# A change to a kernel

A Trainium2 kernel in raw Bass. Each change is traced through the code before it is run; then its result is given, and at the end why.

## The inputs

From the reference program:

~~~python
kernel_name = 'mk_adj_preln_d2_adj_r2_819f32'
~~~

The reference program's inputs, by name, type and shape:

~~~text
x: float32 [3327, 256]
adj: float32 [3327, 3327]
L0_gnn_W1: float32 [256, 64]
L0_gnn_W2: float32 [64, 64]
L0_gnn_W3: float32 [256, 64]
L0_gnn_U1: float32 [2, 256, 256]
L0_gnn_U2: float32 [2, 256, 256]
L0_gnn_U3: float32 [2, 256, 256]
L0_gnn_gamma: float32 [256]
L0_gnn_beta: float32 [256]
L1_gnn_weight: float32 [256, 256]
L1_gnn_bias: float32 [256]
L1_gnn_node_w: float32 [256, 1]
L1_gnn_edge_w: float32 [256, 256]
~~~

## The kernel

This version passes the check below. Parts that the changes do not touch are left out, as marked.

~~~python
from contextlib import ExitStack
import numpy as np
import concourse.bass as bass
from concourse import mybir
ALU = mybir.AluOpType
ACT = mybir.ActivationFunctionType
F32 = mybir.dt.float32
F16 = mybir.dt.float16
BF16 = mybir.dt.bfloat16
AX = mybir.AxisListType
P = 128
N = 3327
NT = -(-N // P)
NPAD = NT * P
D = 256
DA = 64
KC = D // P
HALF = NT // 2
CH = 512
NCH = -(-N // CH)
NPAIR = NT // 2
GRP = 4
NGRP = -(-NT // GRP)
EPS = 1e-5
P_NUC = 0.9
NEG_BIG = -9000000000000000.0
BISECT = 19
LOG_STEP = 8.0
LEAST = 0.9 * (1 - P_NUC) / N
HROW = D + 1
TRIPLES = -(-NT // 3)
BEATS = 2 * BISECT + 2
MARGIN = 2.0 ** -19
PIECES = (0, 7, 14, 20, 26)
NPIECE = len(PIECES) - 1
class Own:
    def __init__(self, eng, sem):
        self.eng, self.sem, self.base, self.n = eng, sem, 0, 0
    def start(self, base):
        self.base, self.n = base, 0
    def link(self, ins):
        self.n += 1
        ins.then_inc(self.sem, 1)
        self.eng.wait_ge(self.sem, self.base + self.n)
def chunk_width(c):
    return min(CH, N - c * CH)
def group_blocks(q):
    return range(GRP * q, min(GRP * q + GRP, NT))
def program(nc, x, adjT, adjR, W1T, W2, W3, U1, U2, U3, gamma, beta, weight, bias, node_w, edge_w, ident_in, out):
    with ExitStack() as ctx:
        def scratch(name, shape):
            return nc.dram_tensor(name, shape, F32, kind="Internal").ap()
        h_d = scratch("h_d", (NT, P, D))
        sx_d = [scratch(f"sx{s}_d", (NT, P, D * (s + 1))) for s in range(2)]
        xa_d = [scratch(f"xa{s}_d", (NT, P, D)) for s in range(2)]
        z_d = scratch("z_d", (NT, P, D))
        x1_d = scratch("x1_d", (P, NT, D))
        psum = [ctx.enter_context(nc.psum_tensor(f"bank{b}", [P, CH], F32)) for b in range(8)]
        def sb_in(stack):
            return lambda name, shape, dt: stack.enter_context(nc.sbuf_tensor(name, shape, dt))
        def sem(name):
            return ctx.enter_context(nc.semaphore(name))
        sb = sb_in(ctx)
        ident = sb("ident", [P, P], F32)
        rinv = sb("rinv", [P, NT], F32)
        cinv = sb("cinv", [P, NT], F32)
        rsum = sb("rsum", [P, NT], F32)
        csum = sb("csum", [P, NT], F32)
        def spread(stat):
            return stat.unsqueeze(2).to_broadcast([P, NT, D])
        def normalize(own, act_in, act_out, v, sq, mean, var, root, inv, tmp):
# ... lines 72 to 76 left out
            own.link(nc.vector.tensor_reduce(var[:], sq[:], AX.X, ALU.add))
            nc.vector.tensor_scalar(var[:], var[:], 1.0 / D, EPS, ALU.mult, ALU.add).then_inc(act_in, 1)
            own.eng.wait_ge(act_in, 2)
            own.eng.wait_ge(act_out, 2)
# ... lines 81 to 86 left out
        def square_and_root(act, act_in, act_out, v, sq, var, root):
            act.wait_ge(act_in, 1)
            nc.scalar.activation(sq[:], v[:], ACT.Square).then_inc(act_out, 1)
            act.wait_ge(act_in, 2)
            nc.scalar.activation(root[:], var[:], ACT.Sqrt).then_inc(act_out, 1)
        with ExitStack() as l0:
            sb0 = sb_in(l0)
            qs = sb0("qs", [P, NPAD], F16)
            kh2 = sb0("kh2", [P, NPAD], F16)
            kl2 = sb0("kl2", [P, NPAD], F16)
            wq2 = sb0("wq2", [P, KC, P], F32)
            wk2 = sb0("wk2", [P, KC, P], F32)
            with ExitStack() as s0:
                sbs = sb_in(s0)
                hb = sbs("hb", [P, NT, HROW], F32)
                phase_h(nc, sem, psum, sb_in, locals())
                layer_step(nc, sem, psum, sb_in, 0, qs, kh2, kl2, adjT, ident, hb, hb,
                           sx_d[0], xa_d[0], rsum, csum)
            with ExitStack() as s1:
                sbs = sb_in(s1)
                x2 = sbs("x2", [P, NT, 2 * D], F32)
                xab = sbs("xab", [P, NT, D], F32)
                phase_between(nc, sem, psum, sb_in, locals())
                layer_step(nc, sem, psum, sb_in, 1, qs, kh2, kl2, adjT, ident, x2, xab,
                           sx_d[1], xa_d[1], rsum, csum)
        with ExitStack() as l1:
            sb1 = sb_in(l1)
            hth = sb1("hth", [P, KC, NPAD], F16)
            htl = sb1("htl", [P, KC, NPAD], F16)
            sup = sb1("sup", [P, NT, 2 * D], F16)
            natt = sb1("natt", [P, NT], F32)
            phase_mid(nc, sem, psum, sb_in, locals())
            phase_edges(nc, sem, psum, sb_in, locals())
def phase_h(nc, sem, psum, sb_in, env):
    x, W1T, W2, W3, ident_in = env["x"], env["W1T"], env["W2"], env["W3"], env["ident_in"]
    ident, hb, h_d = env["ident"], env["hb"], env["h_d"]
    qs, kh2, kl2, wq2, wk2 = (env[n] for n in ("qs", "kh2", "kl2", "wq2", "wk2"))
    with ExitStack() as c:
        sb = sb_in(c)
# ... lines 126 to 132 left out
        loaded, consts, own_dve = sem("h_loaded"), sem("h_consts"), sem("h_own_dve")
# ... lines 134 to 140 left out
        def _(sp):
            sp.dma_start(xs[:], x).then_inc(loaded, 16)
            sp.dma_start(ident[:], ident_in).then_inc(loaded, 16)
            sp.dma_start(w1t[:], W1T).then_inc(loaded, 16)
            sp.dma_start(w2[:], W2).then_inc(loaded, 16)
            for half in range(2):
                sp.dma_start(wk2[:, :, half * DA:(half + 1) * DA],
                             W3.rearrange("(c p) n -> p c n", p=P)).then_inc(loaded, 16)
            with sp.Fori(0, NPAIR) as m:
                for u in range(2):
                    sp.wait_ge(h_ready, 2 * m + u + 1)
                    sp.dma_start(h_d[bass.ds(2 * m + u, 1)].rearrange("a p d -> p (a d)"), flat(hb[:, bass.ds(2 * m + u, 1), 0:D])).then_inc(h_stored, 16)
            sp.wait_ge(h_stored, 16 * NT)
        @block.vector
        def _(dve):
            own = Own(dve, own_dve)
            dve.wait_ge(loaded, 96)
            nc.vector.memset(hb[:, :, D:HROW], 1.0).then_inc(consts, 1)
            env["normalize"](own, var_ready, root_ready, xs, sq, mean, var, root, inv, tmp)
            base = own.n
            PER = 1
            with dve.Fori(0, NPAIR) as m:
                for u in range(2):
                    t = 2 * m + u
                    own.start(base + PER * t)
                    nc.vector.tensor_scalar(flat(hb[:, bass.ds(t, 1), 0:D]), flat(xs[:, bass.ds(t, 1), :]), 0.0, None,
                                            ALU.max).then_inc(h_ready, 1)
                    cols = bass.ds(t * P, P)
                    dve.wait_ge(k_high, t + 1)
                    nc.vector.tensor_tensor(kl2[:, cols], psum[2][:, 0:P], kh2[:, cols], ALU.subtract)
                    dve.wait_ge(q_high, t + 1)
                    own.link(nc.vector.tensor_tensor(qs[DA:P, cols], psum[3][DA:P, 0:P], q16[DA:P, 0, :], ALU.subtract))
                    nc.vector.tensor_copy(qs[0:DA, cols], q16[0:DA, 0, :]).then_inc(qk_taken, 1)
        @block.scalar
        def _(act):
            act.wait_ge(w12_done, 1)
            for half in range(2):
                nc.scalar.activation(wq2[:, :, half * DA:(half + 1) * DA],
                                     psum[0][:, 0:KC * DA].rearrange("p (c n) -> p c n", c=KC), ACT.Copy).then_inc(w12_ready, 1)
            env["square_and_root"](act, var_ready, root_ready, xs, sq, var, root)
            act.sem_inc(qk_taken, 1)
            with act.Fori(0, NPAIR) as m:
                for u in range(2):
                    t = 2 * m + u
                    act.wait_ge(xt_done, t + 1)
                    nc.scalar.activation(xT[:, u], psum[1][:, 0:D].rearrange("p (c n) -> p c n", c=KC), ACT.Copy).then_inc(xt_ready, 1)
                    act.wait_ge(qk_done, t + 1)
                    nc.scalar.activation(kh2[:, bass.ds(t * P, P)], psum[2][:, 0:P], ACT.Copy).then_inc(k_high, 1)
                    act.wait_ge(qk_taken, 1 + t)
                    nc.scalar.activation(q16[:, 0, :], psum[3][:, 0:P], ACT.Copy).then_inc(q_high, 1)
        @block.tensor
        def _(pe):
            pe.wait_ge(loaded, 96)
            for k in range(KC):
                last = nc.tensor.matmul(psum[0][:, k * DA:(k + 1) * DA], w1t[:, k * P:(k + 1) * P], w2[:], start=True, stop=True)
            last.then_inc(w12_done, 1)
            pe.wait_ge(w12_ready, 2)
            pe.sem_inc(xt_ready, 1)
            for m in range(NPAIR):
                for u in range(2):
                    t = 2 * m + u
                    pe.wait_ge(h_ready, t + 1)
                    pe.wait_ge(xt_ready, 1 + t)
                    for k in range(KC):
                        last = nc.tensor.transpose(psum[1][:, k * P:(k + 1) * P], hb[:, t, k * P:(k + 1) * P], ident[:])
                    last.then_inc(xt_done, 1)
                    pe.wait_ge(xt_ready, 1 + t + 1)
                    pe.wait_ge(qk_taken, 1 + t)
                    for w, bank in ((wk2, 2), (wq2, 3)):
                        for k in range(KC):
                            last = nc.tensor.matmul(psum[bank][:, 0:P], w[:, k, :], xT[:, u, k, :], start=(k == 0), stop=(k == KC - 1))
                    last.then_inc(qk_done, 1)
def due(b, start, stop, count):
    def before(x):
        return min(max(x - start, 0), stop - start) * count // (stop - start)
    return range(before(b), before(b + 1))
def roles(g):
    return [r for r in (0, 1, 2) if 3 * g + r < NT]
def load_order(g):
    return [r for r in (2, 0, 1) if r in roles(g)]
def home(g, r):
    return 3 * (g % 2) + (r + g // 2) % 3
def rate(it):
    if it + 1 < BISECT:
        up = 2.0 ** (LOG_STEP / 2 ** (it + 1))
        return up, 1.0 / up
    return 1.0 - MARGIN, 2.0 ** (-LOG_STEP / 2 ** it) * (1.0 - MARGIN)
def layer_step(nc, sem, psum, sb_in, s, qs, kh2, kl2, adjT, ident, s_op, a_op, sx_d, xa_d, rsum, csum):
    SW = D * (s + 1)
    SN = SW + (1 - s)
    tag = f"s{s}_"
    NSLAB = 2 if s else 4
    psL, psT, psA, psS = psum[0:2], psum[2:4], psum[4:6], psum[6:8]
    LOADS = [(g, r) for g in range(TRIPLES) for r in load_order(g)]
    DONE = [(g, r) for g in range(TRIPLES) for r in roles(g)]
    with ExitStack() as c:
        sb = sb_in(c)
        rows = sb(tag + "rows", [P, 6, NPAD], F32)
        dump = sb(tag + "dump", [P, N], BF16)
        adump = sb(tag + "adump", [P, N], BF16)
        slab = sb(tag + "slab", [P, NSLAB, 7, P], F32)
        wT = sb(tag + "wT", [P, 2, CH], F32)
        sx_out = sb(tag + "sx_out", [P, SW], F32)
        xa_out = sb(tag + "xa_out", [P, 2, D], F32)
        mx = sb(tag + "mx", [P, 6, NCH], F32)
        nb, Z, target, mid, hit, mass, kept, rk = (
            sb(tag + n, [P, 6], F32) for n in ("nb", "Z", "target", "mid", "hit", "mass", "kept", "rk"))
        cnt, gap, base, over, sgn, fac = (sb(tag + n, [P, 1], F32) for n in ("cnt", "gap", "base", "over", "sgn", "fac"))
        mean_rate = sb(tag + "mean_rate", [P, BISECT], F32)
        if s == 0:
            colacc = sb("colacc", [P, NT, P], F32)
        S = {n: sem(tag + n) for n in (
            "lg_done", "lg_free", "nb_ready", "exp_done", "w_ready", "rk_ready", "tr_done", "ev_done", "ax_done",
            "acc_free", "slab_used", "sa_free", "sx_stored", "col_done", "rows_zero", "rates", "a_eval", "a_begun", "a_base", "a_over", "a_sgn", "a_fac", "a_mid", "csum_done")}
        xa_stored = [sem(f"{tag}xa_stored{i}") for i in range(2)]
        slab_in = [sem(f"{tag}slab_in{i}") for i in range(NSLAB)]
        mass_done = [sem(f"{tag}mass{r}") for r in range(2)]
        begun, mid_ready, hit_ready = ([sem(f"{tag}{n}{r}") for r in range(2)] for n in ("begun", "mid", "hit"))
        def st(t, g, r):
            k = 3 * (g % 2) + r
            return t[:, k:k + 1]
        def row(g, r):
            return rows[:, home(g, r), 0:N]
        block = c.enter_context(nc.Block())
        @block.sync
        def _(sp):
            for i in range(NPIECE * NT):
                t, p = divmod(i, NPIECE)
                n = PIECES[p + 1] - PIECES[p]
                if i >= NSLAB:
                    sp.wait_ge(S["slab_used"], i - NSLAB + 1)
                    if s == 0:
                        sp.wait_ge(S["col_done"], i - NSLAB + 2)
                sp.dma_start(slab[:, i % NSLAB, 0:n, :], adjT[t, :, PIECES[p]:PIECES[p + 1], :]).then_inc(slab_in[i % NSLAB], 16)
        @block.gpsimd
        def _(pool):
            def column_sums(i):
                p = i % NPIECE
                part = colacc[:, PIECES[p]:PIECES[p + 1], :]
                pool.wait_ge(slab_in[i % NSLAB], 16 * (i // NSLAB + 1))
                pool.wait_ge(S["col_done"], max(i - NPIECE, 0) + 1 + (i >= NPIECE))
                nc.gpsimd.tensor_tensor(part, part, slab[:, i % NSLAB, 0:PIECES[p + 1] - PIECES[p], :], ALU.add).then_inc(S["col_done"], 1)
            if s == 0:
                nc.gpsimd.memset(colacc[:], 0.0).then_inc(S["col_done"], 1)
            for it in range(BISECT):
                up, down = rate(it)
                nc.gpsimd.memset(mean_rate[:, it:it + 1], (up + down) / 2 * (1.0 if it + 1 < BISECT else -1.0)).then_inc(S["rates"], 1)
            if s == 0:
                for i in range(NPIECE * NT):
                    column_sums(i)
        @block.scalar
        def _(act):
            def exponent(l):
                g, r = LOADS[l]
                act.wait_ge(S["nb_ready"], l + 1)
                nc.scalar.activation(row(g, r), row(g, r), ACT.Exp, bias=st(nb, g, r),
                                     accum_out=st(Z, g, r)).then_inc(S["exp_done"], 1)
            def begin(g):
                act.wait_ge(S["exp_done"], LOADS.index((g, 2)) + 1)
                nc.scalar.activation(st(target, g, 2), st(Z, g, 2), ACT.Copy, scale=2.0 * P_NUC).then_inc(S["a_begun"], 1)
                nc.scalar.activation(st(mid, g, 2), st(Z, g, 2), ACT.Copy, scale=-LEAST * 2.0 ** LOG_STEP).then_inc(S["a_begun"], 1)
                act.wait_ge(S["a_begun"], 2 * (g + 1))
            def sides(g, n):
                nc.scalar.activation(base[:], st(mid, g, 2), ACT.Identity, scale=float(N), bias=st(target, g, 2)).then_inc(S["a_base"], 1)
            def settle(g, it):
# ... lines 306 to 316 left out
                act.wait_ge(S["a_fac"], n + 1)
                nc.scalar.activation(st(mid, g, 2), st(mid, g, 2), ACT.Copy, scale=fac[:]).then_inc(S["a_mid"], 1)
                act.wait_ge(S["a_mid"], n + 1)
            def evacuate(n):
                w = P * len(group_blocks(n % NGRP))
                act.wait_ge(S["tr_done"], n + 1)
                if n >= 2:
                    act.wait_ge(S["ax_done"], n - 1)
                nc.scalar.activation(wT[:, n % 2, 0:w], psT[n % 2][:, 0:w], ACT.Copy).then_inc(S["ev_done"], 1)
            def attended(f):
                act.wait_ge(S["ax_done"], NGRP * (f + 1))
                act.wait_ge(S["rk_ready"], f + 1)
                if f >= 2:
                    act.wait_ge(xa_stored[f % 2], 16 * (f // 2))
                nc.scalar.activation(xa_out[:, f % 2], psA[f % 2][:, 0:D], ACT.Copy, scale=rk[:, f % 6:f % 6 + 1]).then_inc(S["acc_free"], 1)
                act.wait_ge(S["acc_free"], f + 1)
                g, r = DONE[f]
                act.dma_start(xa_d[3 * g + r], xa_out[:, f % 2]).then_inc(xa_stored[f % 2], 16)
            def swept(t):
                act.wait_ge(S["slab_used"], NPIECE * (t + 1))
                if t >= 1:
                    act.wait_ge(S["sx_stored"], 16 * t)
                if s == 0:
                    nc.scalar.activation(rsum[:, t:t + 1], psS[t % 2][:, D:D + 1], ACT.Copy)
                nc.scalar.activation(sx_out[:], psS[t % 2][:, 0:SW], ACT.Copy).then_inc(S["sa_free"], 1)
                act.wait_ge(S["sa_free"], t + 1)
                act.dma_start(sx_d[t], sx_out[:]).then_inc(S["sx_stored"], 16)
            def fill(g, b):
                if g >= 1:
                    quads = NGRP * len(roles(g - 1))
                    for n in due(b, 1, 1 + quads, quads):
                        evacuate(3 * NGRP * (g - 1) + n)
                    for n in due(b, 3, 3 + quads, quads):
                        if n % NGRP == NGRP - 1:
                            attended(3 * (g - 1) + n // NGRP)
                    if b == 2:
                        swept(3 * (g - 1) + len(roles(g - 1)) - 1)
                for k in due(b, 12, 32, 2):
                    if g < TRIPLES and k < len(roles(g)) - 1:
# ... lines 356 to 385 left out
        def _(dve):
# ... lines 387 to 396 left out
            def highest(l):
                g, r = LOADS[l]
                dve.wait_ge(S["lg_free"], NCH * (l + 1))
                nc.vector.tensor_reduce(st(nb, g, r), mx[:, home(g, r)], AX.X, ALU.max, negate=True).then_inc(S["nb_ready"], 1)
            def begin(g, r):
                dve.wait_ge(S["exp_done"], LOADS.index((g, r)) + 1)
                nc.vector.tensor_scalar(st(target, g, r), st(Z, g, r), P_NUC, None, ALU.mult).then_inc(begun[r], 1)
                nc.vector.tensor_scalar(st(mid, g, r), st(Z, g, r), LEAST * 2.0 ** LOG_STEP, None, ALU.mult).then_inc(begun[r], 1)
            def evaluate(g, it, r):
                n = BISECT * g + it
# ... lines 407 to 414 left out
            def judge(g, it, r):
                n = BISECT * g + it
                up, down = rate(it)
                dve.wait_ge(mass_done[r], n + 1)
                nc.vector.tensor_scalar(st(hit, g, r), st(mass, g, r), st(target, g, r), up - down, ALU.is_ge, ALU.mult).then_inc(hit_ready[r], 1)
            def move(g, it, r):
                n = BISECT * g + it
                dve.wait_ge(hit_ready[r], n + 1)
                nc.vector.tensor_scalar(st(mid, g, r), st(hit, g, r), rate(it)[1], st(mid, g, r), ALU.add, ALU.mult).then_inc(mid_ready[r], 1)
            def cut(g, r):
                f = 3 * g + r
# ... lines 426 to 432 left out
            def scale(f):
                dve.wait_ge(S["w_ready"], f + 1)
                if f >= 6:
                    dve.wait_ge(S["acc_free"], f - 5)
                nc.vector.reciprocal(rk[:, f % 6:f % 6 + 1], kept[:, f % 6:f % 6 + 1]).then_inc(S["rk_ready"], 1)
# ... lines 438 to 456 left out
                                scale(3 * (g - 1) + q)
                        if g + 1 < TRIPLES:
                            loads = len(roles(g + 1))
                            start = 35 - 9 * loads
                            for n in due(b - 1, start, 35, NCH * loads):
                                if n % NCH == NCH - 1:
                                    highest(3 * (g + 1) + n // NCH)
                            for n in due(b, start, 35, NCH * loads):
                                take(3 * NCH * (g + 1) + n)
                cut(g, 0)
                move(g, BISECT - 1, 1)
                cut(g, 1)
            for q in roles(TRIPLES - 1):
                scale(3 * (TRIPLES - 1) + q)
            if s == 0:
                dve.wait_ge(S["col_done"], 1 + NPIECE * NT)
                nc.vector.tensor_reduce(csum[:], colacc[:], AX.X, ALU.add).then_inc(S["csum_done"], 1)
                dve.wait_ge(S["csum_done"], 1)
        @block.tensor
        def _(pe):
            def logits(n):
                l, ch = divmod(n, NCH)
                g, r = LOADS[l]
                t = 3 * g + r
                w = chunk_width(ch)
                if n >= 2:
                    pe.wait_ge(S["lg_free"], n - 1)
                cols = slice(ch * CH, ch * CH + w)
                lhs = qs[:, t * P:(t + 1) * P]
                nc.tensor.matmul(psL[n % 2][:, 0:w], lhs, kh2[:, cols], start=True, stop=False)
                nc.tensor.matmul(psL[n % 2][:, 0:w], lhs, kl2[:, cols], start=False, stop=True).then_inc(S["lg_done"], 1)
            def sweep(i):
                t, p = divmod(i, NPIECE)
                acc = psS[t % 2][:, 0:SN]
                if p == 0:
                    if t >= 2:
                        pe.wait_ge(S["sa_free"], t - 1)
                    nc.tensor.matmul(acc, ident[:], s_op[:, t, 0:SN], start=True, stop=False)
                pe.wait_ge(slab_in[i % NSLAB], 16 * (i // NSLAB + 1))
                for j in range(PIECES[p], PIECES[p + 1]):
                    ins = nc.tensor.matmul(acc, slab[:, i % NSLAB, j - PIECES[p], :], s_op[:, j, 0:SN], start=False, stop=(j == NT - 1))
                ins.then_inc(S["slab_used"], 1)
            def transposes(n):
                f, q = divmod(n, NGRP)
                g, r = DONE[f]
                if q == 0:
                    pe.wait_ge(S["w_ready"], f + 1)
                if n >= 2:
                    pe.wait_ge(S["ev_done"], n - 1)
                for k, j in enumerate(group_blocks(q)):
                    ins = nc.tensor.transpose(psT[n % 2][:, k * P:(k + 1) * P], rows[:, home(g, r), j * P:(j + 1) * P], ident[:])
                ins.then_inc(S["tr_done"], 1)
            def attend(n):
                f, q = divmod(n, NGRP)
                if q == 0 and f >= 2:
                    pe.wait_ge(S["acc_free"], f - 1)
                pe.wait_ge(S["ev_done"], n + 1)
                for k, j in enumerate(group_blocks(q)):
                    ins = nc.tensor.matmul(psA[f % 2][:, 0:D], wT[:, n % 2, k * P:(k + 1) * P], a_op[:, j, 0:D],
                                           start=(j == 0), stop=(j == NT - 1))
                ins.then_inc(S["ax_done"], 1)
            pe.wait_ge(S["rows_zero"], 1)
            for n in range(3 * NCH):
# ... lines 520 to 536 left out
def phase_between(nc, sem, psum, sb_in, env):
    U1, U2, U3 = env["U1"], env["U2"], env["U3"]
    ident, x2, xab, h_d, z_d = (env[n] for n in ("ident", "x2", "xab", "h_d", "z_d"))
    sx_d, xa_d, rinv, cinv, rsum, csum = (env[n] for n in ("sx_d", "xa_d", "rinv", "cinv", "rsum", "csum"))
    qs, kh2, kl2, wq2, wk2 = (env[n] for n in ("qs", "kh2", "kl2", "wq2", "wk2"))
    with ExitStack() as c:
        sb = sb_in(c)
# ... lines 544 to 556 left out
        def _(sp):
            sp.dma_start(u12[:, :, 0:D], U1[0].rearrange("(c p) n -> p c n", p=P)).then_inc(loaded, 16)
            sp.dma_start(u12[:, :, D:2 * D], U2[0].rearrange("(c p) n -> p c n", p=P)).then_inc(loaded, 16)
            sp.dma_start(u3[:], U3[0].rearrange("(c p) n -> p c n", p=P)).then_inc(loaded, 16)
            with sp.Fori(0, NPAIR) as m:
                for u in range(2):
                    t = 2 * m + u
                    sp.wait_ge(z_ready, 1 + 2 * m)
                    for n, dram in enumerate((sx_d[0], xa_d[0], h_d)):
                        sp.dma_start(tin[:, u, n, :], dram[bass.ds(t, 1)].rearrange("a p d -> p (a d)")).then_inc(t_in[u], 16)
        @block.vector
        def _(dve):
            own = Own(dve, own_dve)
            own.link(nc.vector.tensor_scalar(csum[:], csum[:], 1.0, None, ALU.add))
            own.link(nc.vector.tensor_scalar(csum[:], csum[:], 1e-12, None, ALU.max))
            own.link(nc.vector.reciprocal(cinv[:], csum[:]))
            own.link(nc.vector.tensor_scalar(rsum[:], rsum[:], 1e-12, None, ALU.max))
            own.link(nc.vector.reciprocal(rinv[:], rsum[:]))
            PER = 5
            with dve.Fori(0, NPAIR) as m:
                for u in range(2):
                    t = 2 * m + u
                    own.start(5 + PER * t)
                    t1 = bass.ds(t, 1)
                    cols = bass.ds(t * P, P)
                    dve.wait_ge(t_in[u], 48 * (m + 1))
                    own.link(nc.vector.tensor_scalar(flat(x2[:, t1, 0:D]), tin[:, u, 0], rinv[:, t1], None, ALU.mult))
                    own.link(nc.vector.tensor_scalar(flat(x2[:, t1, D:2 * D]), tin[:, u, 0], cinv[:, t1], None, ALU.mult))
                    own.link(nc.vector.tensor_copy(flat(xab[:, t1, :]), tin[:, u, 1]))
                    dve.wait_ge(k_high, t + 1)
                    nc.vector.tensor_tensor(kl2[:, cols], psum[2][:, 0:P], kh2[:, cols], ALU.subtract)
                    dve.wait_ge(q_high, t + 1)
                    nc.vector.tensor_tensor(qs[DA:P, cols], psum[3][DA:P, 0:P], q16[DA:P, :], ALU.subtract)
                    nc.vector.tensor_copy(qs[0:DA, cols], q16[0:DA, :])
                    dve.wait_ge(uz_done, t + 1)
                    dve.wait_ge(z_stored, 16 + 16 * t)
                    own.link(nc.vector.tensor_tensor(z[:, u], psum[5][:, 0:D], tin[:, u, 2], ALU.add))
                    own.link(nc.vector.scalar_tensor_tensor(out=z[:, u], in0=psum[4][:, 0:D], scalar=rinv[:, t1], in1=z[:, u],
                                                            op0=ALU.mult, op1=ALU.add))
                    nc.vector.scalar_tensor_tensor(out=z[:, u], in0=psum[4][:, D:2 * D], scalar=cinv[:, t1], in1=z[:, u],
                                                   op0=ALU.mult, op1=ALU.add).then_inc(z_ready, 1)
                    dve.wait_ge(z_ready, 1 + t + 1)
        @block.scalar
        def _(act):
            with act.Fori(0, NPAIR) as m:
                for u in range(2):
                    t = 2 * m + u
                    act.wait_ge(xt_done, t + 1)
                    nc.scalar.activation(xT[:, u], psum[1][:].rearrange("p (c n) -> p c n", n=P), ACT.Copy).then_inc(xt_ready, 1)
                    act.wait_ge(qk_done, t + 1)
                    nc.scalar.activation(kh2[:, bass.ds(t * P, P)], psum[2][:, 0:P], ACT.Copy).then_inc(k_high, 1)
                    act.wait_ge(z_ready, 1 + t)
                    nc.scalar.activation(q16[:], psum[3][:, 0:P], ACT.Copy).then_inc(q_high, 1)
                    act.wait_ge(z_ready, 1 + t + 1)
                    act.dma_start(z_d[bass.ds(t, 1)].rearrange("a p d -> p (a d)"), z[:, u]).then_inc(z_stored, 16)
            act.wait_ge(z_stored, 16 + 16 * NT)
        @block.tensor
        def _(pe):
            pe.wait_ge(loaded, 48)
            pe.sem_inc(xt_ready, 1)
            pe.sem_inc(z_ready, 1)
            pe.sem_inc(z_stored, 16)
            with pe.Fori(0, NPAIR) as m:
                for u in range(2):
                    t = 2 * m + u
                    pe.wait_ge(t_in[u], 48 * (m + 1))
                    pe.wait_ge(xt_ready, 1 + t)
                    for n in range(2):
                        for k in range(KC):
                            b = n * KC + k
                            last = nc.tensor.transpose(psum[1][:, b * P:(b + 1) * P], tin[:, u, n, k * P:(k + 1) * P], ident[:])
                    last.then_inc(xt_done, 1)
                    pe.wait_ge(xt_ready, 1 + t + 1)
                    pe.wait_ge(z_ready, 1 + t)
                    for w, bank in ((wk2, 2), (wq2, 3)):
                        for k in range(KC):
                            last = nc.tensor.matmul(psum[bank][:, 0:P], w[:, k, :], xT[:, u, KC + k, :], start=(k == 0), stop=(k == KC - 1))
                    last.then_inc(qk_done, 1)
                    for k in range(KC):
                        nc.tensor.matmul(psum[4][:], xT[:, u, k, :], u12[:, k, :], start=(k == 0), stop=(k == KC - 1))
                    for k in range(KC):
                        last = nc.tensor.matmul(psum[5][:, 0:D], xT[:, u, KC + k, :], u3[:, k, :], start=(k == 0), stop=(k == KC - 1))
                    last.then_inc(uz_done, 1)
def flat(ap):
    return ap.rearrange("p a d -> p (a d)")
def phase_mid(nc, sem, psum, sb_in, env):
    U1, U2, U3 = env["U1"], env["U2"], env["U3"]
    ident, z_d, x1_d = env["ident"], env["z_d"], env["x1_d"]
    sx_d, xa_d, rinv, cinv = (env[n] for n in ("sx_d", "xa_d", "rinv", "cinv"))
    hth, htl, sup, natt = (env[n] for n in ("hth", "htl", "sup", "natt"))
    with ExitStack() as c:
        sb = sb_in(c)
# ... lines 649 to 676 left out
        def _(sp):
            def w2d(ap):
                return ap.rearrange("(c p) n -> p c n", p=P)
            sp.dma_start(u12[:, :, 0:D], w2d(U1[1])).then_inc(loaded, 16)
            sp.dma_start(u12[:, :, D:2 * D], w2d(U2[1])).then_inc(loaded, 16)
            sp.dma_start(u3[:], w2d(U3[1])).then_inc(loaded, 16)
            sp.dma_start(wt[:], w2d(env["weight"])).then_inc(loaded, 16)
            sp.dma_start(ew[:], w2d(env["edge_w"])).then_inc(loaded, 16)
            sp.dma_start(nw[:, :, 0], env["node_w"]).then_inc(loaded, 16)
            sp.dma_start(gam[:], env["gamma"]).then_inc(loaded, 16)
            sp.dma_start(bet[:], env["beta"]).then_inc(loaded, 16)
            sp.dma_start(xx[:], env["x"]).then_inc(loaded, 16)
            with sp.Fori(0, NPAIR) as m:
                for u in range(2):
                    t = 2 * m + u
                    sp.wait_ge(y_ready, 1 + 2 * m)
                    sp.dma_start(tin[:, u, 0:2, :].rearrange("p a d -> p (a d)"), flat(sx_d[1][bass.ds(t, 1)].rearrange("a p d -> p a d"))).then_inc(t_in[u], 16)
                    for n, dram in ((2, xa_d[1]), (3, z_d)):
                        sp.dma_start(tin[:, u, n, :], flat(dram[bass.ds(t, 1)].rearrange("a p d -> p a d"))).then_inc(t_in[u], 16)
            sp.wait_ge(x1_ready, 1)
            sp.dma_start(x1_d, xx[:]).then_inc(x1_stored, 16)
            sp.wait_ge(x1_stored, 16)
        @block.vector
        def _(dve):
            own = Own(dve, own_dve)
            dve.wait_ge(loaded, 144)
            with dve.Fori(0, NPAIR) as m:
                for u in range(2):
                    t = 2 * m + u
                    t1 = bass.ds(t, 1)
                    own.start(2 * t)
                    yt = flat(y[:, t1, :])
                    dve.wait_ge(t_in[u], 48 * (m + 1))
                    dve.wait_ge(uz_done, t + 1)
                    own.link(nc.vector.tensor_tensor(yt, psum[5][:, 0:D], tin[:, u, 3], ALU.add))
                    own.link(nc.vector.scalar_tensor_tensor(out=yt, in0=psum[4][:, 0:D], scalar=rinv[:, t1], in1=yt,
                                                            op0=ALU.mult, op1=ALU.add))
                    nc.vector.scalar_tensor_tensor(out=yt, in0=psum[4][:, D:2 * D], scalar=cinv[:, t1], in1=yt,
                                                   op0=ALU.mult, op1=ALU.add).then_inc(y_ready, 1)
            dve.wait_ge(y_ready, 1 + NT)
            own.start(2 * NT)
            env["normalize"](own, var_ready[0], root_ready[0], y, sq, mean, var, root, inv, tmp)
            wide = [P, NT, D]
            own.link(nc.vector.tensor_tensor(y[:], y[:], gam[:].unsqueeze(1).to_broadcast(wide), ALU.mult))
            own.link(nc.vector.tensor_tensor(y[:], y[:], bet[:].unsqueeze(1).to_broadcast(wide), ALU.add))
            nc.vector.tensor_tensor(xx[:], xx[:], y[:], ALU.add).then_inc(x1_ready, 1)
            dve.wait_ge(x1_ready, 1)
            own.link(nc.vector.tensor_copy(y[:], xx[:]))
            env["normalize"](own, var_ready[1], root_ready[1], y, sq, mean, var, root, inv, tmp)
            base = 2 * NT + own.n
            dve.sem_inc(ht_done, 1)
            with dve.Fori(0, NT) as t:
                t1 = bass.ds(t, 1)
                cols = bass.ds(t * P, P)
                dve.wait_ge(ht_done, 1 + t)
                nc.vector.tensor_scalar(h2[:], flat(y[:, t1, :]), 0.0, None, ALU.max).then_inc(h2_ready, 1)
                dve.wait_ge(hi_ready, 2 * (t + 1))
                nc.vector.tensor_tensor(htl[:, :, cols], psum[2][:, 0:D].rearrange("p (c n) -> p c n", c=KC), hth[:, :, cols], ALU.subtract)
                nc.vector.tensor_tensor(flat(sup[:, t1, D:2 * D]), psum[3][:, 0:D], flat(sup[:, t1, 0:D]), ALU.subtract)
                nc.vector.tensor_copy(natt_in[:, t1], psum[5][:, 0:1]).then_inc(pr_taken, 1)
            own.start(base)
            dve.wait_ge(na[0], 1)
            nc.vector.tensor_reduce(col[:, 0:1], natt[:], AX.X, ALU.max).then_inc(na[1], 1)
            dve.wait_ge(na[2], 1)
            nc.vector.tensor_scalar(col[:, 1:2], col[:, 1:2], -1.0, None, ALU.mult).then_inc(na[3], 1)
            dve.wait_ge(na[5], 1)
            own.link(nc.vector.reciprocal(col[:, 2:3], col[:, 3:4]))
            own.link(nc.vector.tensor_scalar(natt[:], natt[:], col[:, 2:3], None, ALU.mult))
        @block.gpsimd
        def _(pool):
            pool.wait_ge(pr_taken, 1 + NT)
            nc.gpsimd.affine_select(out=natt[:], in_=natt_in[:], pattern=[[-P, NT]], base=N - 1, channel_multiplier=-1,
                                    compare_op=ALU.is_ge, fill=-3e38).then_inc(na[0], 1)
            pool.wait_ge(na[1], 1)
            nc.gpsimd.partition_all_reduce(col[:, 1:2], col[:, 0:1], P, bass.bass_isa.ReduceOp.max).then_inc(na[2], 1)
            pool.wait_ge(na[4], 1)
            nc.gpsimd.partition_all_reduce(col[:, 3:4], col[:, 2:3], P, bass.bass_isa.ReduceOp.add).then_inc(na[5], 1)
        @block.scalar
        def _(act):
            with act.Fori(0, NT) as t:
                act.wait_ge(xt_done, t + 1)
                act.wait_ge(y_ready, 1 + t)
                nc.scalar.activation(xT[:, 0:4], psum[0][:].rearrange("p (c n) -> p c n", n=P), ACT.Copy)
                nc.scalar.activation(xT[:, 4:6], psum[1][:, 0:D].rearrange("p (c n) -> p c n", n=P), ACT.Copy).then_inc(xt_ready, 1)
            for n in range(2):
                env["square_and_root"](act, var_ready[n], root_ready[n], y, sq, var, root)
            with act.Fori(0, NT) as t:
                cols = bass.ds(t * P, P)
                act.wait_ge(ht_done, 1 + t + 1)
                nc.scalar.activation(hT[:], psum[1][:, 0:D].rearrange("p (c n) -> p c n", n=P), ACT.Copy).then_inc(ht_ready, 1)
                act.wait_ge(pr_done, t + 1)
                nc.scalar.activation(hth[:, :, cols], psum[2][:, 0:D].rearrange("p (c n) -> p c n", c=KC), ACT.Copy).then_inc(hi_ready, 1)
                nc.scalar.activation(flat(sup[:, bass.ds(t, 1), 0:D]), psum[3][:, 0:D], ACT.Copy).then_inc(hi_ready, 1)
            act.wait_ge(na[3], 1)
            nc.scalar.activation(natt[:], natt[:], ACT.Exp, bias=col[:, 1:2], accum_out=col[:, 2:3]).then_inc(na[4], 1)
        @block.tensor
        def _(pe):
            pe.wait_ge(loaded, 144)
            for semaphore in (xt_ready, y_ready, ht_ready, pr_taken):
                pe.sem_inc(semaphore, 1)
            with pe.Fori(0, NPAIR) as m:
                for u in range(2):
                    t = 2 * m + u
                    pe.wait_ge(t_in[u], 48 * (m + 1))
                    pe.wait_ge(xt_ready, 1 + t)
                    for n in range(3):
                        for k in range(KC):
                            b = n * KC + k
                            last = nc.tensor.transpose(psum[b // 4][:, (b % 4) * P:(b % 4 + 1) * P], tin[:, u, n, k * P:(k + 1) * P], ident[:])
                    last.then_inc(xt_done, 1)
                    pe.wait_ge(xt_ready, 1 + t + 1)
                    pe.wait_ge(y_ready, 1 + t)
                    for n in range(2):
                        for k in range(KC):
                            nc.tensor.matmul(psum[4][:, n * D:(n + 1) * D], xT[:, n * KC + k, :], u12[:, k, n * D:(n + 1) * D],
                                             start=(k == 0), stop=(k == KC - 1))
                    for k in range(KC):
                        last = nc.tensor.matmul(psum[5][:, 0:D], xT[:, 2 * KC + k, :], u3[:, k, :], start=(k == 0), stop=(k == KC - 1))
                    last.then_inc(uz_done, 1)
            with pe.Fori(0, NT) as t:
                pe.wait_ge(h2_ready, t + 1)
                pe.wait_ge(ht_ready, 1 + t)
                for k in range(KC):
                    last = nc.tensor.transpose(psum[1][:, k * P:(k + 1) * P], h2[:, k * P:(k + 1) * P], ident[:])
                last.then_inc(ht_done, 1)
                pe.wait_ge(ht_ready, 1 + t + 1)
                pe.wait_ge(pr_taken, 1 + t)
                for d in range(KC):
                    for k in range(KC):
                        nc.tensor.matmul(psum[2][:, d * P:(d + 1) * P], ew[:, k, d * P:(d + 1) * P], hT[:, k, :], start=(k == 0), stop=(k == KC - 1))
                for k in range(KC):
                    nc.tensor.matmul(psum[3][:, 0:D], hT[:, k, :], wt[:, k, :], start=(k == 0), stop=(k == KC - 1))
                for k in range(KC):
                    last = nc.tensor.matmul(psum[5][:, 0:1], hT[:, k, :], nw[:, k, :], start=(k == 0), stop=(k == KC - 1))
                last.then_inc(pr_done, 1)
def phase_edges(nc, sem, psum, sb_in, env):
    ident, adjR, x1_d, out = env["ident"], env["adjR"], env["x1_d"], env["out"]
    hth, htl, sup, natt = (env[n] for n in ("hth", "htl", "sup", "natt"))
    psL, psT, psA = psum[0:2], psum[2:4], psum[4:6]
    with ExitStack() as c:
        sb = sb_in(c)
# ... lines 818 to 828 left out
        S = {n: sem("e_" + n) for n in (
            "bias_in", "adj_in0", "adj_in1", "xr_in0", "xr_in1", "lg_done", "lg_free", "nb_ready", "exp_done", "w_ready",
            "tr_done", "hi_done", "lo_done", "ax_done", "out_ready", "out_stored0", "out_stored1", "own_dve", "zero", "pen_ready")}
        def tiles(eng, body):
            with eng.Fori(0, (NT - 2) // 2) as m:
                body(2 * m, m, 0, False)
                body(2 * m + 1, m, 1, False)
            body(NT - 2, NT // 2 - 1, 0, False)
            body(NT - 1, NT // 2 - 1, 1, True)
        block = c.enter_context(nc.Block())
        @block.sync
        def _(sp):
            def load(t, u):
                sp.dma_start(adj[:, u], flat(adjR[bass.ds(t, 1)].rearrange("a p d -> p a d"))).then_inc(S[f"adj_in{u}"], 16)
            def load_x(t, u):
                sp.dma_start(xr[:, u], flat(x1_d[:, bass.ds(t, 1), :])).then_inc(S[f"xr_in{u}"], 16)
            def store(t, u):
                sp.dma_start(flat(out[:, bass.ds(t, 1), :]), o[:, u]).then_inc(S[f"out_stored{u}"], 16)
            sp.dma_start(bias[:], env["bias"]).then_inc(S["bias_in"], 16)
            for t in range(2):
                load(t, t)
                load_x(t, t)
            with sp.Fori(1, NT // 2) as m:
                for u in range(2):
                    t = 2 * m + u
                    sp.wait_ge(S["w_ready"], t - 1)
                    load(t, u)
                    sp.wait_ge(S["out_ready"], t + 1)
                    load_x(t, u)
                    store(t - 2, u)
            for t in range(NT - 2, NT):
                sp.wait_ge(S["out_ready"], 2 + t + 1)
                store(t, t % 2)
            for u in range(2):
                sp.wait_ge(S[f"out_stored{u}"], 16 + 16 * (NT // 2))
        @block.gpsimd
        def _(pool):
            with pool.Fori(0, NT // 2) as m:
                for u in range(2):
                    t = 2 * m + u
                    pool.wait_ge(S["adj_in%d" % u], 16 * (m + 1))
                    pool.wait_ge(S["exp_done"], t + 1)
                    nc.gpsimd.tensor_tensor(em[:, u], em[:, u], adj[:, u], ALU.mult).then_inc(S["w_ready"], 1)
        @block.scalar
        def _(act):
            def exps(t, par):
                act.wait_ge(S["nb_ready"], t + 1)
                act.wait_ge(S["out_ready"], t + 1)
                nc.scalar.activation(em[:, par, 0:N], em[:, par, 0:N], ACT.Exp, bias=nb[:, par:par + 1],
                                     accum_out=den[:, par:par + 1]).then_inc(S["exp_done"], 1)
            def body(t, m, par, last):
                if not last:
                    exps(t + 1, 1 - par)
                for q in range(NGRP):
                    g = NGRP * t + q
                    b = (NGRP * par + q) % 2
                    w = P * len(group_blocks(q))
                    act.wait_ge(S["tr_done"], g + 1)
                    act.wait_ge(S["ax_done"], g + 1)
                    nc.scalar.activation(wh[:, b, 0:w], psT[b][:, 0:w], ACT.Copy).then_inc(S["hi_done"], 1)
            act.wait_ge(S["zero"], 1)
            exps(0, 0)
            tiles(act, body)
        @block.vector
        def _(dve):
            own = Own(dve, S["own_dve"])
            nc.vector.memset(em[:, :, N:NPAD], 0.0).then_inc(S["zero"], 1)
            PER = 3
            def penalty(t, par, m):
                dve.wait_ge(S[f"adj_in{par}"], 16 * (m + 1))
                if not isinstance(t, int):
                    dve.wait_ge(S["lg_done"], NCH * (t - 1))
                nc.vector.tensor_scalar(pen[:, par, 0:N], adj[:, par, 0:N], 0.0, NEG_BIG, ALU.is_le, ALU.mult).then_inc(S["pen_ready"], 1)
            def take(t, par):
                for ch in range(NCH):
                    b = (NCH * par + ch) % 2
                    w = chunk_width(ch)
                    dve.wait_ge(S["lg_done"], NCH * t + ch + 1)
                    nc.vector.tensor_scalar(em[:, par, ch * CH:ch * CH + w], psL[b][:, 0:w], 1.0, None, ALU.mult, ALU.max,
                                            accum_out=mx[:, par, ch:ch + 1]).then_inc(S["lg_free"], 1)
                dve.wait_ge(S["lg_free"], 2 + NCH * (t + 1))
                nc.vector.tensor_reduce(nb[:, par:par + 1], mx[:, par], AX.X, ALU.max, negate=True).then_inc(S["nb_ready"], 1)
            def body(t, m, par, last):
                own.start(1 + PER * t)
                if not last:
                    take(t + 1, 1 - par)
                for q in range(NGRP):
                    b = (NGRP * par + q) % 2
                    w = P * len(group_blocks(q))
                    dve.wait_ge(S["hi_done"], NGRP * t + q + 1)
                    nc.vector.tensor_tensor(wl[:, b, 0:w], psT[b][:, 0:w], wh[:, b, 0:w], ALU.subtract).then_inc(S["lo_done"], 1)
                if not isinstance(t, int):
                    penalty(t + 2, par, m + 1)
                own.link(nc.vector.reciprocal(fac[:, par:par + 1], den[:, par:par + 1]))
                own.link(nc.vector.tensor_tensor(fac[:, par:par + 1], fac[:, par:par + 1], natt[:, bass.ds(t, 1)], ALU.mult))
                dve.wait_ge(S[f"xr_in{par}"], 16 * m + 16)
                own.link(nc.vector.tensor_tensor(xr[:, par], xr[:, par], bias[:], ALU.add))
                dve.wait_ge(S[f"out_stored{par}"], 16 + 16 * m)
                dve.wait_ge(S["ax_done"], 2 + NGRP * (t + 1))
                nc.vector.scalar_tensor_tensor(out=o[:, par], in0=psA[par][:, 0:D], scalar=fac[:, par:par + 1], in1=xr[:, par],
                                               op0=ALU.mult, op1=ALU.add).then_inc(S["out_ready"], 1)
            dve.wait_ge(S["bias_in"], 16)
            for u in range(2):
                dve.sem_inc(S[f"out_stored{u}"], 16)
            own.start(0)
            own.link(nc.vector.tensor_copy(identb[:], ident[:]))
            for u in range(2):
                penalty(u, u, 0)
            take(0, 0)
            tiles(dve, body)
        @block.tensor
        def _(pe):
            def scores(t, par):
                rows = bass.ds(t * P, P)
                pe.wait_ge(S["pen_ready"], t + 1)
                for ch in range(NCH):
                    b = (NCH * par + ch) % 2
                    w = chunk_width(ch)
                    cols = slice(ch * CH, ch * CH + w)
                    pe.wait_ge(S["lg_free"], NCH * t + ch + 1)
                    n = 0
                    for lhs, rhs in ((hth, hth), (hth, htl), (htl, hth)):
                        for k in range(KC):
                            ins = nc.tensor.matmul(psL[b][:, 0:w], lhs[:, k, rows], rhs[:, k, cols], start=(n == 0), stop=False)
                            n += 1
                    ins = nc.tensor.matmul(psL[b][:, 0:w], identb[:], pen[:, par, cols], start=False, stop=True)
                    ins.then_inc(S["lg_done"], 1)
            def body(t, m, par, last):
                if not last:
                    scores(t + 1, 1 - par)
                pe.wait_ge(S["w_ready"], t + 1)
                for q in range(NGRP + 1):
                    if q < NGRP:
                        b = (NGRP * par + q) % 2
                        pe.wait_ge(S["lo_done"], NGRP * t + q + 1)
                        for n, j in enumerate(group_blocks(q)):
                            ins = nc.tensor.transpose(psT[b][:, n * P:(n + 1) * P], em[:, par, j * P:(j + 1) * P], ident[:])
                        ins.then_inc(S["tr_done"], 1)
                    if q >= 1:
                        b = (NGRP * par + q - 1) % 2
                        if q == 1:
                            pe.wait_ge(S["out_ready"], t + 1)
                        pe.wait_ge(S["lo_done"], 2 + NGRP * t + q)
                        acc = psA[par][:, 0:D]
                        for n, j in enumerate(group_blocks(q - 1)):
                            blk = slice(n * P, (n + 1) * P)
                            nc.tensor.matmul(acc, wh[:, b, blk], sup[:, j, 0:D], start=(j == 0), stop=False)
                            nc.tensor.matmul(acc, wh[:, b, blk], sup[:, j, D:2 * D], start=False, stop=False)
                            ins = nc.tensor.matmul(acc, wl[:, b, blk], sup[:, j, 0:D], start=False, stop=(j == NT - 1))
                        ins.then_inc(S["ax_done"], 1)
            pe.wait_ge(S["zero"], 1)
            for n in ("lg_free", "ax_done", "lo_done", "out_ready"):
                pe.sem_inc(S[n], 2)
            scores(0, 0)
            tiles(pe, body)
_OUT = (P, NT, D)
def kernel(**inputs):
# ... lines 986 to 992 left out
    def wide(v):
        return np.ascontiguousarray(np.broadcast_to(v[None, :], (P, v.shape[0])))
# ... lines 995 to 1007 left out
    args = {k: nc.dram_tensor(k + "_dram", v.shape, mybir.dt.from_np(v.dtype), kind="ExternalInput").ap() for k, v in arrays.items()}
    out = nc.dram_tensor("out_dram", _OUT, F32, kind="ExternalOutput").ap()
# ... lines 1010 to 1014 left out
~~~

## The check

Each version is built for the chip and then run in the instruction-level simulator with its race detector on. The run must end, and the outputs must be finite and agree with the reference within bounds. A version can fail by a data race, a semaphore race, a deadlock, NaN or inf, wrong values, a read of memory that it has not written, or a refusal by the build. The simulator fills memory that was never written with NaN and refuses most reads of bytes that still belong to an earlier tile. The race detector takes semaphore waits and drains, with what follows from them, as order. Queue order serves between TensorE's matmuls and transposes, except in the row-tile case below; on another engine it does not order a compute instruction's write after an earlier compute instruction's read, whatever the distance. It also counts as data races, when nothing orders them, two engines on one PSUM bank and 32-partition quadrant, reads included; two matmuls from different row tiles of one tiling mode into one bank and quadrant; and two Pool instructions in which different Q7 cores both read or both write the same 16 partitions, the cores being counted from each operand's start partition. A wait on an engine's compute instruction covers its earlier compute instructions. Most reads of SBUF or PSUM bytes last written under another tensor's name are refused, padding included.

## Change 1, to the kernel above

~~~diff
--- before.py
+++ after.py
@@ -27,7 +27,7 @@
 BISECT = 19
 LOG_STEP = 8.0
 LEAST = 0.9 * (1 - P_NUC) / N
-HROW = D + 1
+HROW = D + 1 + NT
 TRIPLES = -(-NT // 3)
 BEATS = 2 * BISECT + 2
 MARGIN = 2.0 ** -19
@@ -101,7 +101,7 @@
                 hb = sbs("hb", [P, NT, HROW], F32)
                 phase_h(nc, sem, psum, sb_in, locals())
                 layer_step(nc, sem, psum, sb_in, 0, qs, kh2, kl2, adjT, ident, hb, hb,
-                           sx_d[0], xa_d[0], rsum, csum)
+                           sx_d[0], xa_d[0], rsum, csum, adjR)
             with ExitStack() as s1:
                 sbs = sb_in(s1)
                 x2 = sbs("x2", [P, NT, 2 * D], F32)
@@ -155,7 +155,8 @@
         def _(dve):
             own = Own(dve, own_dve)
             dve.wait_ge(loaded, 96)
-            nc.vector.memset(hb[:, :, D:HROW], 1.0).then_inc(consts, 1)
+            nc.vector.memset(hb[:, :, D:D + 1], 1.0).then_inc(consts, 1)
+            nc.vector.memset(hb[:, :, D + 1:HROW], 0.0).then_inc(consts, 1)
             env["normalize"](own, var_ready, root_ready, xs, sq, mean, var, root, inv, tmp)
             base = own.n
             PER = 1
@@ -225,9 +226,10 @@
         up = 2.0 ** (LOG_STEP / 2 ** (it + 1))
         return up, 1.0 / up
     return 1.0 - MARGIN, 2.0 ** (-LOG_STEP / 2 ** it) * (1.0 - MARGIN)
-def layer_step(nc, sem, psum, sb_in, s, qs, kh2, kl2, adjT, ident, s_op, a_op, sx_d, xa_d, rsum, csum):
+def layer_step(nc, sem, psum, sb_in, s, qs, kh2, kl2, adjT, ident, s_op, a_op, sx_d, xa_d, rsum, csum, adjR=None):
     SW = D * (s + 1)
     SN = SW + (1 - s)
+    SX = NT if s == 0 else 0
     tag = f"s{s}_"
     NSLAB = 2 if s else 4
     psL, psT, psA, psS = psum[0:2], psum[2:4], psum[4:6], psum[6:8]
@@ -248,7 +250,9 @@
         cnt, gap, base, over, sgn, fac = (sb(tag + n, [P, 1], F32) for n in ("cnt", "gap", "base", "over", "sgn", "fac"))
         mean_rate = sb(tag + "mean_rate", [P, BISECT], F32)
         if s == 0:
-            colacc = sb("colacc", [P, NT, P], F32)
+            strip = sb("strip", [P, 2, 7 * P], F32)
+            strip_in = [sem(f"strip_in{i}") for i in range(2)]
+            parts = sb("parts", [P, NT, 1 + NT], F32)
         S = {n: sem(tag + n) for n in (
             "lg_done", "lg_free", "nb_ready", "exp_done", "w_ready", "rk_ready", "tr_done", "ev_done", "ax_done",
             "acc_free", "slab_used", "sa_free", "sx_stored", "col_done", "rows_zero", "rates", "a_eval", "a_begun", "a_base", "a_over", "a_sgn", "a_fac", "a_mid", "csum_done")}
@@ -269,25 +273,16 @@
                 n = PIECES[p + 1] - PIECES[p]
                 if i >= NSLAB:
                     sp.wait_ge(S["slab_used"], i - NSLAB + 1)
-                    if s == 0:
-                        sp.wait_ge(S["col_done"], i - NSLAB + 2)
                 sp.dma_start(slab[:, i % NSLAB, 0:n, :], adjT[t, :, PIECES[p]:PIECES[p + 1], :]).then_inc(slab_in[i % NSLAB], 16)
+                if s == 0:
+                    if i >= 2:
+                        sp.wait_ge(S["slab_used"], i - 1)
+                    sp.dma_start(strip[:, i % 2, 0:n * P], adjR[t, :, PIECES[p] * P:PIECES[p + 1] * P]).then_inc(strip_in[i % 2], 16)
         @block.gpsimd
         def _(pool):
-            def column_sums(i):
-                p = i % NPIECE
-                part = colacc[:, PIECES[p]:PIECES[p + 1], :]
-                pool.wait_ge(slab_in[i % NSLAB], 16 * (i // NSLAB + 1))
-                pool.wait_ge(S["col_done"], max(i - NPIECE, 0) + 1 + (i >= NPIECE))
-                nc.gpsimd.tensor_tensor(part, part, slab[:, i % NSLAB, 0:PIECES[p + 1] - PIECES[p], :], ALU.add).then_inc(S["col_done"], 1)
-            if s == 0:
-                nc.gpsimd.memset(colacc[:], 0.0).then_inc(S["col_done"], 1)
             for it in range(BISECT):
                 up, down = rate(it)
                 nc.gpsimd.memset(mean_rate[:, it:it + 1], (up + down) / 2 * (1.0 if it + 1 < BISECT else -1.0)).then_inc(S["rates"], 1)
-            if s == 0:
-                for i in range(NPIECE * NT):
-                    column_sums(i)
         @block.scalar
         def _(act):
             def exponent(l):
@@ -337,7 +332,7 @@
                 if t >= 1:
                     act.wait_ge(S["sx_stored"], 16 * t)
                 if s == 0:
-                    nc.scalar.activation(rsum[:, t:t + 1], psS[t % 2][:, D:D + 1], ACT.Copy)
+                    nc.scalar.activation(parts[:, t, :], psS[t % 2][:, D:SN + NT], ACT.Copy).then_inc(S["col_done"], 1)
                 nc.scalar.activation(sx_out[:], psS[t % 2][:, 0:SW], ACT.Copy).then_inc(S["sa_free"], 1)
                 act.wait_ge(S["sa_free"], t + 1)
                 act.dma_start(sx_d[t], sx_out[:]).then_inc(S["sx_stored"], 16)
@@ -469,9 +464,10 @@
             for q in roles(TRIPLES - 1):
                 scale(3 * (TRIPLES - 1) + q)
             if s == 0:
-                dve.wait_ge(S["col_done"], 1 + NPIECE * NT)
-                nc.vector.tensor_reduce(csum[:], colacc[:], AX.X, ALU.add).then_inc(S["csum_done"], 1)
-                dve.wait_ge(S["csum_done"], 1)
+                dve.wait_ge(S["col_done"], NT)
+                nc.vector.tensor_reduce(csum[:], parts[:, :, 1:1 + NT].rearrange("p t j -> p j t"), AX.X, ALU.add).then_inc(S["csum_done"], 1)
+                nc.vector.tensor_copy(rsum[:], parts[:, :, 0]).then_inc(S["csum_done"], 1)
+                dve.wait_ge(S["csum_done"], 2)
         @block.tensor
         def _(pe):
             def logits(n):
@@ -488,13 +484,20 @@
             def sweep(i):
                 t, p = divmod(i, NPIECE)
                 acc = psS[t % 2][:, 0:SN]
+                whole = psS[t % 2][:, 0:SN + SX]
                 if p == 0:
                     if t >= 2:
                         pe.wait_ge(S["sa_free"], t - 1)
-                    nc.tensor.matmul(acc, ident[:], s_op[:, t, 0:SN], start=True, stop=False)
+                    nc.tensor.matmul(whole, ident[:], s_op[:, t, 0:SN + SX], start=True, stop=False)
                 pe.wait_ge(slab_in[i % NSLAB], 16 * (i // NSLAB + 1))
                 for j in range(PIECES[p], PIECES[p + 1]):
                     ins = nc.tensor.matmul(acc, slab[:, i % NSLAB, j - PIECES[p], :], s_op[:, j, 0:SN], start=False, stop=(j == NT - 1))
+                if s == 0:
+                    pe.wait_ge(strip_in[i % 2], 16 * (i // 2 + 1))
+                    for j in range(PIECES[p], PIECES[p + 1]):
+                        k = j - PIECES[p]
+                        ins = nc.tensor.matmul(psS[t % 2][:, SN + j:SN + j + 1], strip[:, i % 2, k * P:(k + 1) * P], s_op[:, 0, D:SN],
+                                               start=False, stop=(j == NT - 1), skip_group_check=True)
                 ins.then_inc(S["slab_used"], 1)
             def transposes(n):
                 f, q = divmod(n, NGRP)
~~~

### Trace

1. The diff, hunk by hunk.
 - `HROW` goes from 257 to 283 (D=256, NT=26), so `hb` becomes [128, 26, 283].
 - The first `layer_step` call also passes `adjR`; the second call does not.
 - `phase_h`: the memset of `hb` is split into ones at column 256 and zeros at 257..282; `consts` is now raised twice.
 - `layer_step`: signature gains `adjR=None`; `SX` is 26 or 0.
 - `colacc` goes; `strip` [128, 2, 896], `strip_in[0..1]` and `parts` [128, 26, 27] come.
 - SP: the `col_done` wait goes, a strip DMA follows each slab DMA.
 - Pool: `column_sums` and the `colacc` memset go.
 - Act `swept`: PSUM columns 256..282 go to `parts`, raising `col_done`.
 - DVE tail: `csum` is reduced from `parts`, `rsum` copied from it.
 - PE `sweep`: a wider opening matmul, plus single-column strip matmuls, in `psum[6:8]`.

2. Space. In layer 0, `hb` grows by 26·26·4 = 2704 bytes per partition, `strip` costs 7168 and `parts` 2808, while `colacc` returns 13312. The net is −632 bytes. During `phase_h` only the 2704 bytes of `hb` are added, with none of the 79872-byte `rows` allocated yet. Neither place looks strained.

3. Are all 283 columns of `hb` written before use? Columns 0..255 of each t come from `nc.vector.tensor_scalar(flat(hb[:, bass.ds(t, 1), 0:D])...`, column 256 from the 1.0 memset and 257..282 from the 0.0 memset. The three ranges are disjoint, so the two adjacent DVE memsets need no order between them. No printed line waits on `consts`, and a second increment from the same engine could only make a value larger. Other users of `hb` slice `0:D` or single 128-column blocks, so the new row pitch reaches them only as a stride.

4. Do the strips compute column sums? The old code summed `slab[p, j, c]` over t and then c, giving `csum[p, j]`. In `sweep`, `slab` is stationary and `s_op[:, j]` moving, so `slab[p, j, c]` is adjacency row 128t+c, column 128j+p. The old result is thus the sum of column 128j+p over all rows. The new strip holds `adjR[t, :, PIECES[p] * P:...]`, where the partition is row 128t+k. With the strip block stationary and the ones in `s_op[:, 0, D:SN]` moving, output partition c is the sum over k of row 128t+k, column 128j+c. It lands at `SN + j`, that is 257+j. Summing over t gives the same `csum[c, j]`. All 128 partitions of the ones column are 1, even for the padding row; the contents of padding row 3327 in `adjR` are prepared in the left-out part of `kernel`.

5. Shape and type of `adjR`. `phase_edges` loads it as `flat(adjR[bass.ds(t, 1)].rearrange("a p d -> p a d"))` into `adj[:, u]`, and Pool multiplies all of `em[:, u]` by it; `em` reaches NPAD = 3328. So the row is 3328 wide, and the last piece, 20·128..26·128 = 2560..3328, ends exactly there. Its dtype stands in the left-out lines of `phase_edges` and `kernel`. The strip is F32 and the DMA issues from SP; the Trainium skill's DMA page says a casting DMA belongs to GpSimd. A 2-byte `adjR` would therefore be refused, but the printed lines do not show one. This stays a residual risk.

6. Accumulation bits. At p=0, `nc.tensor.matmul(whole, ident[:], s_op[:, t, 0:SN + SX], start=True, stop=False)` writes columns 0..282, 1132 bytes, within a 2 KiB bank. The PSUM page of the Trainium skill says such a first matmul clears the bank's bits and sets those of the columns it writes, later ones without it adding. The 26 zero columns thus start at 0 with bits set. Each strip column 257+j is then hit once per t, at the piece containing j. No second start occurs in the bank before t+2, so nothing clears the bits.

7. Does the stop of `acc` close the group too early? For p=3, `acc` gets stop at j=25, and then strips j=20..25 write with `start=False`. On the chip stop has no effect. Those matmuls carry `skip_group_check=True`, so the group bookkeeping is explicitly bypassed for them. The `acc` matmuls of pieces 0..3 all precede that stop and follow the opening start of the same t.

8. Operand legality: stationary [128,128] F32, moving [128,1] F32, output [128,1] fp32 in PSUM. `phase_mid` prints the one-column output `psum[5][:, 0:1]`, so width 1 has a counterpart, and the operands here are 4-byte throughout. All 128 rows are used, so only one row tile exists.

9. Strip slots. For i=0 and 1 there is no wait. For i=2, slot 0, SP waits `slab_used` ≥ 1, and that increment now sits on the last strip matmul of sweep 0. For i=50, it waits ≥ 49, meaning sweep 48 is done. For i=103 (last), slot 1, it waits ≥ 102, sweep 101. PE waits `strip_in[i % 2]` at 16·(i//2+1): i=0 →16, i=2 →32, i=103 →832 = 16·52. Only one DMA per semaphore is in flight, since i+2 follows consumption of i. Widths per piece are 7, 7, 6, 6 blocks and PE reads exactly those, so a stale tail of a slot is never read.

10. Does the extra SP wait make a cycle? Slab i+1 queues behind strip i, which needs sweep i−2. That sweep needs slab i−2 and strip i−2, both earlier in the SP queue. The order is well founded. Slab reuse at i=4 waits `slab_used` ≥ 1. With `column_sums` gone, PE is the only slab reader, and in-order PE completion covers the slab matmuls under the strip's increment. The dropped `col_done` wait had only Pool to guard against.

11. `swept(t)`: `act.wait_ge(S["slab_used"], NPIECE * (t + 1))` now covers the strip matmuls as well. The parts copy reads columns 256..282, 27 wide, matching `parts[:, t, :]`. The next instruction raises `sa_free`, and PE waits for `sa_free` ≥ t−1 before reopening the bank at t; that wait covers the earlier ACT copy too. Meanwhile PE works in the other bank, so no bank is shared.

12. `col_done`: all printed Pool increments are gone, and ACT raises it once per t, 26 times. The last `swept` is at g=9, b=2: 3·8+2−1 = 25. DVE's `wait_ge(S["col_done"], NT)` needs exactly 26. The preceding `scale` calls for the last triple have already issued, so ACT's `attended` waits on `rk_ready` can still complete. No printed ACT wait depends on DVE work after the tail.

13. DVE tail. `parts[:, :, 1:1 + NT].rearrange("p t j -> p j t")` gives [128, 26, 26] with t innermost, and X reduction yields [128, 26], the shape of `csum`. `parts[:, :, 0]` is [128, 26] for `rsum` and holds the row sum plus the identity's 1, as the deleted ACT copy did. Both instructions raise `csum_done` and DVE waits for 2, so `phase_between` reads settled values. For s=1, SX=0, and no strip, `parts` or `adjR` access is reached.

14. Weighing. Arithmetic, slot reuse, semaphore totals, PSUM bits and space all close. The riskiest new access is the strip accumulation into columns 257..282 and its ACT read; the `slab_used` wait with the increment on the last strip matmul closes it. What remains is the unseen dtype and padding of `adjR`, and the treatment of the bypassed group. The forecast is a pass.

Verdict before the run: it passes the check (chance of passing: 83 in 100).

### Result

The version passed the check. It also gave the right result on a Trainium2 chip.

## Why change 1 passed

A near version failed with a data race:

~~~text
PsumBankConflict: PSUM bank conflict (core 0): PE WRITE(bank4) and the earlier Activation READ(bank4) both use PSUM bank 4, partitions 0-31, and nothing orders them: the earlier instruction is Activation instruction #275 and engine PE is only synchronized with Activation instructions through #272.
Prior Instruction I-1391 : ACT Activation wait:S[s0_rk_ready]>=1 out=[dt.float32@s0_xa_out_set:[[512, 128], [1, 256]]] in=[dt.float32@bank4_set:[[512, 128], [1, 256]], 0, dt.float32@s0_rk_set:[[6, 128], [1, 1]], 0] func=ActivationFunctionType.Copy  update:S[s0_acc_free]++1
[cut]
~~~

From that version to this one (the hunks that bear on the fault; 5 others are left out):

~~~diff
--- before.py
+++ after.py
@@ -251,5 +253,5 @@
             strip = sb("strip", [P, 2, 7 * P], F32)
             strip_in = [sem(f"strip_in{i}") for i in range(2)]
-            psC = psA[0][:, 2 * P:2 * P + NT]
+            parts = sb("parts", [P, NT, 1 + NT], F32)
         S = {n: sem(tag + n) for n in (
             "lg_done", "lg_free", "nb_ready", "exp_done", "w_ready", "rk_ready", "tr_done", "ev_done", "ax_done",
@@ -331,5 +333,5 @@
                     act.wait_ge(S["sx_stored"], 16 * t)
                 if s == 0:
-                    nc.scalar.activation(rsum[:, t:t + 1], psS[t % 2][:, D:D + 1], ACT.Copy)
+                    nc.scalar.activation(parts[:, t, :], psS[t % 2][:, D:SN + NT], ACT.Copy).then_inc(S["col_done"], 1)
                 nc.scalar.activation(sx_out[:], psS[t % 2][:, 0:SW], ACT.Copy).then_inc(S["sa_free"], 1)
                 act.wait_ge(S["sa_free"], t + 1)
@@ -482,19 +485,19 @@
                 t, p = divmod(i, NPIECE)
                 acc = psS[t % 2][:, 0:SN]
+                whole = psS[t % 2][:, 0:SN + SX]
                 if p == 0:
                     if t >= 2:
                         pe.wait_ge(S["sa_free"], t - 1)
-                    nc.tensor.matmul(acc, ident[:], s_op[:, t, 0:SN], start=True, stop=False)
+                    nc.tensor.matmul(whole, ident[:], s_op[:, t, 0:SN + SX], start=True, stop=False)
                 pe.wait_ge(slab_in[i % NSLAB], 16 * (i // NSLAB + 1))
                 for j in range(PIECES[p], PIECES[p + 1]):
                     ins = nc.tensor.matmul(acc, slab[:, i % NSLAB, j - PIECES[p], :], s_op[:, j, 0:SN], start=False, stop=(j == NT - 1))
-                ins.then_inc(S["slab_used"], 1)
                 if s == 0:
                     pe.wait_ge(strip_in[i % 2], 16 * (i // 2 + 1))
                     for j in range(PIECES[p], PIECES[p + 1]):
                         k = j - PIECES[p]
-                        ins = nc.tensor.matmul(psC[:, j:j + 1], strip[:, i % 2, k * P:(k + 1) * P], s_op[:, 0, D:SN],
-                                               start=(t == 0), stop=(t == NT - 1), skip_group_check=True)
-                    ins.then_inc(S["col_done"], 1)
+                        ins = nc.tensor.matmul(psS[t % 2][:, SN + j:SN + j + 1], strip[:, i % 2, k * P:(k + 1) * P], s_op[:, 0, D:SN],
+                                               start=False, stop=(j == NT - 1), skip_group_check=True)
+                ins.then_inc(S["slab_used"], 1)
             def transposes(n):
                 f, q = divmod(n, NGRP)
~~~

The easiest break is sharing a PSUM bank between the new column sums and another engine's read. In the near version `psC = psA[0][:, 2 * P:2 * P + NT]` put them in `psum[4]`. That is also the bank `attended` reads, as `psA[f % 2][:, 0:D]`. The printed ACT instruction waits `s0_rk_ready` >= 1 and reads bank4, so it is `attended(0)`. The printed PE sync reaches ACT only through #272, while this read is #275. The PE writer is cut from the message; it is likely a `psC` strip matmul, because no printed wait holds those for `acc_free`. Different columns do not help: the stated check counts two engines on one bank and quadrant, and the PSUM page says such pairs collide on the chip.

This version writes `psS[t % 2][:, SN + j:SN + j + 1]`, in the bank the sweep already owns. `pe.wait_ge(S["sa_free"], t - 1)` holds reopening until `swept` has read it; the `sa_free` increment follows the `parts` copy and covers it. In the other direction, `ins.then_inc(S["slab_used"], 1)` now follows the strip matmuls, so `act.wait_ge(S["slab_used"], NPIECE * (t + 1))` covers them.

The zeros in `hb` give each strip column a zero start with its bit set. A later `attend` start would have cleared `psC`'s bits in the near version; not run past the race.

The trace in hindsight. The forecast was right. Steps 6 and 11 decided it: the opening `whole` matmul starts columns 0..282, and `sa_free` with the moved `slab_used` orders PE and ACT on the bank.

Step 3 is false in "Other users of `hb` slice `0:D` or single 128-column blocks": `sweep` also reads `s_op[:, j, 0:SN]` (257 columns), `s_op[:, t, 0:SN + SX]` (283) and `s_op[:, 0, D:SN]` (1). Step 3 also left open how PE sees the memsets; `pe.wait_ge(h_ready, t + 1)` covers them.

Step 12's 26 increments rest partly on left-out lines of `fill`. The pass settles the doubts of steps 4, 5 and 7: `adjR`'s padding and dtype, and the treatment of the bypassed group.

To carry over. When an accumulation is added to spare columns of a PSUM bank, check every other engine's access to that whole bank and quadrant, and place it where the bank's existing waits already order both directions.
